# Ordering the Scalar and Vector engines' PSUM reads of the projection results in the GAT kernel's prologue

A Trainium2 kernel in raw Bass, reviewed for correctness before it was run.

## The reference

~~~python
import numpy as np
import jax
import jax.numpy as jnp
def _softmax(x, axis=-1):
    return jax.nn.softmax(x, axis=axis)
def _gelu(x):
    return jax.nn.gelu(x, approximate=True)
def _silu(x):
    return jax.nn.silu(x)
def _sigmoid(x):
    return jax.nn.sigmoid(x)
def _layernorm(x, axis=-1, eps=1e-05):
    m = jnp.mean(x, axis=axis, keepdims=True)
    v = jnp.var(x, axis=axis, keepdims=True)
    return (x - m) / jnp.sqrt(v + eps)
def _scatter_add(tgt, idx, src, axis=0):
    return tgt.at[idx].add(src)
def _segment_sum(src, seg, n):
    return jax.ops.segment_sum(src, seg, n)
kernel_name = 'mk_adj_resnorm_d1_adj_r2_649efa'
def setup_inputs(seed: int=0):
    np.random.seed(seed)
    _w = jnp.asarray
    def _rec_inputs():
        import jax
        import jax.numpy as jnp
        _gk = jax.random.key(seed)
        x = -0.000929 + 1 * jax.random.normal(jax.random.fold_in(_gk, 1), (8192, 128), jnp.float32)
        _w = (1.0 + jnp.arange(8192, dtype=jnp.float32)) ** (-0.5)
        _w = _w / _w.mean()
        _pij = jnp.clip(0.00195312 * _w[:, None] * _w[None, :], 0.0, 1.0)
        _a = jax.random.uniform(jax.random.fold_in(_gk, 2), (8192, 8192)) < _pij
        _af = _a.astype(jnp.float32)
        adj = _af
        return (x, adj)
    x, adj = _rec_inputs()
    def _L0_gnn_setup():
        import jax, jax.numpy as jnp
        import numpy as np
        N, IN_DIM, OUT_DIM, HEADS = (2048, 128, 128, 4)
        D_K = OUT_DIM // HEADS
        NEG_SLOPE = 0.2
        key = jax.random.key(seed)
        k1, k2, k3, k4, k5 = jax.random.split(key, 5)
        H = jax.random.normal(k1, (N, IN_DIM), dtype=jnp.float32)
        A = jax.random.randint(k2, (N, N), 0, 2).astype(jnp.float32)
        W = jax.random.normal(k3, (OUT_DIM, IN_DIM), dtype=jnp.float32) * (1.0 / np.sqrt(IN_DIM))
        a_l = jax.random.normal(k4, (HEADS, D_K), dtype=jnp.float32) * 0.1
        a_r = jax.random.normal(k5, (HEADS, D_K), dtype=jnp.float32) * 0.1
        return {'H': H, 'A': A, 'W': W, 'a_l': a_l, 'a_r': a_r}
    _L0_gnn_all = _L0_gnn_setup()
    _L0_gnn_in = {k: v for k, v in _L0_gnn_all.items() if k in ('W', 'a_l', 'a_r')}
    del _L0_gnn_all
    return {'x': x, 'adj': adj, 'L0_gnn_W': _L0_gnn_in['W'], 'L0_gnn_a_l': _L0_gnn_in['a_l'], 'L0_gnn_a_r': _L0_gnn_in['a_r']}
def reference(x, adj, L0_gnn_W, L0_gnn_a_l, L0_gnn_a_r):
    import jax
    import jax.numpy as jnp
    def _L0_gnn_ref(H, A, W, a_l, a_r):
        import jax, jax.numpy as jnp
        import numpy as np
        N, IN_DIM, OUT_DIM, HEADS = (2048, 128, 128, 4)
        D_K = OUT_DIM // HEADS
        NEG_SLOPE = 0.2
        n = H.shape[0]
        A_tilde = A + jnp.eye(n, dtype=A.dtype)
        mask = A_tilde > 0
        Wh = (H @ W.T).reshape(n, HEADS, D_K)
        score_l = jnp.einsum('nhd,hd->nh', Wh, a_l)
        score_r = jnp.einsum('nhd,hd->nh', Wh, a_r)
        e = score_l[:, :, None] + score_r.T[None, :, :]
        e = jnp.where(e >= 0, e, NEG_SLOPE * e)
        e = jnp.where(mask[:, None, :], e, -jnp.inf)
        alpha = jax.nn.softmax(e, axis=2)
        out = jnp.einsum('nhm,mhd->nhd', alpha, Wh).reshape(n, OUT_DIM)
        return jax.nn.elu(out)
    x = _layernorm(x + _L0_gnn_ref(x, adj, L0_gnn_W, L0_gnn_a_l, L0_gnn_a_r), axis=-1)
    return x
_drawn_inputs = setup_inputs
def setup_inputs(seed=0):
    import zlib
    import numpy as np
    out = dict(_drawn_inputs(seed))
    spreads = {}
    factors = {}
    for name, (base, spread) in spreads.items():
        noise = np.random.default_rng([zlib.crc32(name.encode()), seed]).standard_normal(out[name].shape)
        drawn = base * np.exp(spread * noise) if base else spread * noise
        out[name] = jnp.asarray(drawn.astype(out[name].dtype))
    for name, factor in factors.items():
        out[name] = (out[name] * factor).astype(out[name].dtype)
    return out
~~~

## The kernel before

This version failed with a data race:

~~~text
PsumBankConflict: PSUM bank conflict (core 0): Activation READ(psum) and the earlier DVE READ(psum) both use PSUM bank 2, partitions 0-31, and nothing orders them: the earlier instruction is DVE instruction #10 and engine Activation is only synchronized with DVE instructions through #7. Two engines may not access one 2048-byte PSUM bank within the same 32-partition quadrant at the same time, reads included and whether or not their bytes overlap (here partitions 0-127 on DVE and 0-127 on Activation): the bank is one single-ported RAM per partition and the hardware does not arbitrate. On trn2 the NEFF runs to completion and NRT reports TRAINIUM_NC_ERROR_TYPE_PSUM_COLLISION (NRT_EXEC_COMPLETED_WITH_ERR, code 1004), a colliding read can return corrupted data and a colliding Activation or DVE write is mostly dropped; measured for every pairing of a PE write, an Activation read or write and a DVE read or write in one block, clean across quadrants and across banks. Order the two with a semaphore wait, or put them on different banks. (neuron-cc's scheduler fences such pairs, in a pass concourse does not run; Tile serializes the accesses to each PSUM bank.)
Prior Instruction I-43146 : DVE TensorTensor out=[dt.float32@acache_set+4096:[[16384, 128], [1, 4], [16, 4]]] in=[dt.float32@psum_set+1152:[[3584, 128], [512, 2], [136, 2], [1, 4]], dt.float32@fac_set+4:[[8, 128], [1, 4], [0, 4]]] op=AluOpType.mult  update:S[lc_done]++1
[cut]
~~~

Parts that the change does not touch are left out, as marked.

~~~python
import numpy as np
import concourse.bass as bass
from concourse import mybir
from contextlib import ExitStack
def gat_kernel(nc, x, adj, W, a_l, a_r, out):
    fp32, bf16, fp8, i16, i32 = mybir.dt.float32, mybir.dt.bfloat16, mybir.dt.float8e4, mybir.dt.int16, mybir.dt.int32
    ALU, ACT, AX = mybir.AluOpType, mybir.ActivationFunctionType, mybir.AxisListType
    P = 128
    N, D = x.shape
    H, DK = a_l.shape
    SLOPE, EPS = 0.2, 1e-5
    NT = N // P
    SUB = 8
    HALF = SUB * P
    CHUNK = 2 * HALF
    NC = N // CHUNK
    JC = 2 * SUB
    STEPS = NT // 2
    BITS = 4
    QUADS = NT // BITS
    E = DK + 1
    S3 = 3 * E
    VW = 2 * S3
    WH = H * DK + 2 * H
    XG = NT // 4
    G = 8
    NG = NT // G
    EVERY_STEPS = STEPS // NG
    BIG = 2.0 ** 100
    BIT_VALUE = [2.0 ** -6, 2.0 ** -5, 2.0 ** -3, 2.0]
    FACTOR = [0.125 / v for v in BIT_VALUE]
    UNITS = [[(0, half, 2 * pair + u) for u in range(2)] for half in range(2) for pair in range(2)]
    UNITS += [[(c, u, h) for u in range(2)] for c in range(1, NC) for h in range(H)]
    PASSES = len(UNITS)
    JUST_MADE = 2
    Q = PASSES * STEPS
    WHERE = [(w, s) for w in range(PASSES) for s in range(STEPS)]
    def narrow(w):
        return UNITS[w][0][2] != UNITS[w][1][2]
    BLOCKS = [(0, half, m) for half in range(2) for m in range(QUADS)] + [(c, half, m) for c in range(1, NC) for m in range(QUADS) for half in range(2)]
    NB = len(BLOCKS)
    BLOCK_NO = {b: n for n, b in enumerate(BLOCKS)}
    AHEAD = 2
    FIRST_TURNS = {0: 2, 1: 3, 2: 4, 4: 5, 6: 6, 7: 7, 9: 8, 11: 9, 13: 10, 15: 11, 17: 12, 19: 13, 21: 14, 23: 15}
# ... lines 45 to 51 left out
    TURNED = [turned_at(q) for q in range(Q)]
# ... lines 53 to 68 left out
    ON_VECTOR = [0]
    for q in range(Q):
        ON_VECTOR.append(ON_VECTOR[q] + (on_vector(q) > 0))
    FINISHED = [(1, range(0, SUB)), (3, range(SUB, JC))] + [(4 * c + 3, range(JC)) for c in range(1, NC)]
    ROWS_DONE = [sum(len(js) for _, js in FINISHED[:e]) for e in range(len(FINISHED) + 1)]
    BR, CR, VR, VS, AH = 6, 3, 4, 3, 3
    ITEMS = 4 * SUB
    PB = 512 // S3
    FIRST_BANKS = ITEMS // 2 // PB
    IN_BANK = [PB] * (FIRST_BANKS + 1) + [PB - 1] * 3
    BANKS = len(IN_BANK)
    START = [sum(IN_BANK[:b]) for b in range(BANKS)]
    PLACE = [(b, k) for b in range(BANKS) for k in range(IN_BANK[b])]
    assert len(PLACE) == ITEMS
    ctx = ExitStack()
    with ctx:
        def sb(name, shape, dt):
            return ctx.enter_context(nc.sbuf_tensor(name, shape, dt))
        def sem(name):
            return ctx.enter_context(nc.semaphore(name))
        l_dram = nc.dram_tensor("l_scratch", [NC, H, JC, P], fp32, kind="Internal").ap()
        v_dram = nc.dram_tensor("v_scratch", [H, P, NT, VW], bf16, kind="Internal").ap()
# ... lines 91 to 124 left out
        VF = 2 * G * 2 * E
# ... lines 126 to 128 left out
        WHOLE = 4 * QUADS * HALF // 4
# ... lines 130 to 141 left out
        psum = ctx.enter_context(nc.psum_tensor("psum", [P, BANKS, 512], fp32))
        trp = ctx.enter_context(nc.psum_tensor("trp", [P, HALF // 2], fp32))
# ... lines 144 to 146 left out
        x_in = [sem(f"x_in{s}") for s in range(4)]
        x_tr, x_copied, wh_done, wh_copied = sem("x_tr"), sem("x_copied"), sem("wh_done"), sem("wh_copied")
        sc_done, lc_done = sem("sc_done"), sem("lc_done")
        l_tr, l_copied, l_stored, l_back, lrw_done = sem("l_tr"), sem("l_copied"), sem("l_stored"), sem("l_back"), sem("lrw_done")
        rmax1_done, rmax_done, rtab_done, dr_done = sem("rmax1_done"), sem("rmax_done"), sem("rtab_done"), sem("dr_done")
# ... lines 152 to 161 left out
        var_done, vrs_done, nmr_done, y_ready, y_stored = (sem(s) for s in ("var_done", "vrs_done", "nmr_done", "y_ready", "y_stored"))
        block = ctx.enter_context(nc.Block())
        def wait(eng, s, value):
            if not (isinstance(value, int) and value <= 0):
                eng.wait_ge(s, value)
        def rows_of(c, half):
            return slice(c * CHUNK + half * HALF, c * CHUNK + (half + 1) * HALF)
        @block.sync
        def _(sp):
            def load_x(g):
                wait(sp, x_tr, g - 3)
                sp.dma_start(xs[:, g % 4], x[g * 4 * P:(g + 1) * 4 * P, :].rearrange("(j p) d -> p j d", p=P)).then_inc(x_in[g % 4], 16)
            def load_block(n, parts=range(2)):
                c, half, m = BLOCKS[n]
                wait(sp, tr_done, n - 1)
                for part in parts:
                    rows = adj[rows_of(c, half), m * BITS * P:(m + 1) * BITS * P][part * HALF // 2:(part + 1) * HALF // 2]
                    sp.dma_start(abuf[:, n % 2, part * SUB // 2:(part + 1) * SUB // 2],
                                 rows.rearrange("(j p) m -> p j m", p=P)).then_inc(a_loaded[n % 2], 16)
            def store_l(c):
                sp.wait_ge(l_copied, c + 1)
                sp.dma_start(l_dram[c].rearrange("h j p -> (h j) p"), l_t[0:H * JC, c]).then_inc(l_stored, 16)
            def load_lrow(w):
                if w >= 2:
                    sp.wait_ge(cmp_act, (w - 1) * STEPS)
                    sp.wait_ge(cmp_dve, ON_VECTOR[(w - 1) * STEPS])
                c, half, h = UNITS[w][0]
                if narrow(w):
                    src = l_dram[c:c + 1, h:h + 2, half * SUB:(half + 1) * SUB].rearrange("o u j n -> o u (j n)").to_broadcast([P, 2, HALF])
                    sp.dma_start(lrow[:, w % 2], src).then_inc(lrow_in[w % 2], 16)
                else:
                    src = l_dram[c:c + 1, h].rearrange("o j n -> o (j n)").to_broadcast([P, CHUNK])
                    sp.dma_start(lrow[:, w % 2].rearrange("p u n -> p (u n)"), src).then_inc(lrow_in[w % 2], 16)
            def load_v(q):
                w, s = WHERE[q]
                h = UNITS[w][0][2]
                sp.wait_ge(mm_done, q - VR + 1)
                if q == JUST_MADE * STEPS:
                    sp.wait_ge(v_rest, JUST_MADE * NG)
                    for n in range(JUST_MADE * NG - VS, JUST_MADE * NG):
                        sp.wait_ge(v_out[n % VS], 16 * (n // VS + 1))
                if narrow(w):
                    sp.dma_start(vring[:, q % VR], v_dram[h:h + 2, :, 2 * s:2 * s + 2].rearrange("u q t w -> q u (t w)")).then_inc(v_in[q % VR], 16)
                else:
                    sp.dma_start(vring[:, q % VR, 0], v_dram[h, :, 2 * s:2 * s + 2].rearrange("q t w -> q (t w)")).then_inc(v_in[q % VR], 16)
            def store_v(n):
                h, g = 2 * (n // NG), n % NG
                sp.wait_ge(v_lo, n + 1)
                sp.dma_start(v_dram[h:h + 2, :, G * g:G * g + G].rearrange("u q t w -> q u (t w)"),
                             vt[:, n % VS].rearrange("q u t b e -> q u (t b e)")).then_inc(v_out[n % VS], 16)
            def as_bytes(rows, c, half, s):
                return rows[rows_of(c, half), :].rearrange("(j s w) d -> s w j d", s=2, w=P // 2)[s]
            def load_xr(c, half):
                for s in range(2):
                    sp.dma_start(zz[s::2, half * SUB:(half + 1) * SUB], as_bytes(x, c, half, s)).then_inc(xr_in, 16)
            def store_y(c, half, rows_done):
                sp.wait_ge(y_ready, rows_done)
                for s in range(2):
                    sp.dma_start(as_bytes(out, c, half, s), zz[s::2, half * SUB:(half + 1) * SUB]).then_inc(y_stored, 16)
            sp.dma_start(w_nat[:, :], W[:, :]).then_inc(w_in, 16)
            sp.dma_start(acol[:, 0:1], a_l.rearrange("h (k o) -> (h k) o", o=1)).then_inc(a_in, 16)
            sp.dma_start(acol[:, 1:2], a_r.rearrange("h (k o) -> (h k) o", o=1)).then_inc(a_in, 16)
            for g in range(XG):
                load_x(g)
                if g in (5, 8, 11, 14):
                    load_block((g - 5) // 6, [(g - 5) // 3 % 2])
            store_l(0)
            sp.wait_ge(l_stored, 16)
            load_lrow(0)
            load_xr(0, 0)
            for c in range(1, NC):
                store_l(c)
            loaded, turned = 2, AHEAD
            for q in range(Q):
                w, s = WHERE[q]
                while loaded < NB and loaded - 1 <= turned:
                    load_block(loaded)
                    loaded += 1
                if w < JUST_MADE and s % EVERY_STEPS == 1:
                    store_v(q // EVERY_STEPS)
                if JUST_MADE * STEPS <= q + VR - 1 < Q:
                    load_v(q + VR - 1)
                turned += len(TURNED[q])
                if s == 3 and w + 1 < PASSES:
                    if w == 0:
                        sp.wait_ge(l_stored, 16 * NC)
                    load_lrow(w + 1)
                if w == 2 and s == 4:
                    sp.wait_ge(v_lo, JUST_MADE * NG)
                    load_xr(0, 1)
                if w == 2 and s == 22:
                    store_y(0, 0, ROWS_DONE[1])
                if w % 4 == 0 and w > 0:
                    c = w // 4
                    if s == 24:
                        for half in range(2):
                            if (c - 1, half) != (0, 0):
                                store_y(c - 1, half, ROWS_DONE[c + 1])
                    if s == 28:
                        sp.wait_ge(y_stored, 32 * 2 * c)
                        for half in range(2):
                            load_xr(c, half)
            assert loaded == NB
            for half in range(2):
                store_y(NC - 1, half, ROWS_DONE[-1])
            sp.wait_ge(y_stored, 32 * 2 * NC)
        @block.tensor
        def _(pe):
            pe.wait_ge(consts, 1)
            pe.wait_ge(w_in, 16)
            nc.tensor.transpose(psum[:, BANKS - 1, 0:P], w_nat[:, :], identf[:, :]).then_inc(w_tr, 1)
            pe.wait_ge(ablk_done, 1)
            nc.tensor.matmul(psum[:, BANKS - 2, 0:2 * H], w_nat[:, :], ablk[:, :], start=True, stop=True).then_inc(wa_done, 1)
            pe.wait_ge(wt_done, 2)
            def turn_x(g):
                pe.wait_ge(x_in[g % 4], 16 * (g // 4 + 1))
                wait(pe, x_copied, g - 1)
                for j in range(4):
                    last = nc.tensor.transpose(psum[:, g % 2, j * P:(j + 1) * P], xs[:, g % 4, j], identf[:, :])
                last.then_inc(x_tr, 1)
            def project(g):
                pe.wait_ge(x_copied, g + 1)
                wait(pe, wh_copied, 2 * (g - 1))
                wait(pe, lc_done, g - 1)
                for j in range(4):
                    last = nc.tensor.matmul(psum[:, 2 + 2 * (g % 2) + j // 2, (j % 2) * WH:(j % 2 + 1) * WH], x_t[:, g % 2, j], w_t[:, :],
                                            start=(j % 2 == 0), stop=True, skip_group_check=True)
                last.then_inc(wh_done, 1)
            def turn_l(c):
                pe.wait_ge(lc_done, 4 * (c + 1))
                nc.tensor.transpose(psum[0:H * JC, BANKS - 1, 0:P], lcols[:, c], identf[:, :]).then_inc(l_tr, 1)
            def turn_l_back(c):
                pe.wait_ge(l_copied, c + 1)
                nc.tensor.transpose(psum[:, BANKS - 1, P + c * H * JC:P + (c + 1) * H * JC], l_t[0:H * JC, c],
                                    identf[0:H * JC, 0:H * JC]).then_inc(l_back, 1)
            def turn_block(n):
                pe.wait_ge(a_loaded[n % 2], 32 * (n // 2 + 1))
                wait(pe, evac_done, n)
                for k in range(BITS):
                    for j in range(SUB):
                        block_hi = abuf[:, n % 2, j, k * P:(k + 1) * P].bitcast(bf16)[:, 1::2]
                        last = nc.tensor.matmul(trp[:, j * P // 2:(j + 1) * P // 2], block_hi, pack[:, k], start=(k == 0 and j == 0), stop=True,
                                                skip_group_check=True)
                last.then_inc(tr_done, 1)
            for g in range(XG + 1):
                if g < XG:
                    turn_x(g)
                if g > 0:
                    project(g - 1)
                if g > 4 and g % 4 == 1:
                    turn_l(g // 4 - 1)
                if g > 4 and g % 4 == 2:
                    turn_l_back(g // 4 - 1)
                if g == 13:
                    pe.wait_ge(pack_made, 1)
                    turn_block(0)
            turn_block(1)
            turn_l(NC - 1)
            turn_l_back(NC - 1)
            def step(q):
                w, s = WHERE[q]
                opened = set()
                def product(mask, u, j, b, values):
                    bank, at = PLACE[(b * 2 + u) * SUB + j]
                    opening = s == 0 and bank not in opened
                    if opening:
                        opened.add(bank)
                        wait(pe, bank_free, BANKS * (w - 1) + bank + 1)
                    return nc.tensor.matmul(psum[:, bank, at * S3:(at + 1) * S3], mask[:, j * P:(j + 1) * P], values,
                                            start=opening, stop=True, skip_group_check=True)
                def values(u, i, b):
                    if w < JUST_MADE:
                        return vt[:, q // EVERY_STEPS % VS, u, 2 * (s % EVERY_STEPS) + i, b]
                    at = i * VW + b * S3
                    return vring[:, q % VR, u if narrow(w) else 0, at:at + S3]
                ORDER = [(i, u, j) for i in range(2) for u in range(2) for j in range(SUB)]
                if s == 0:
                    ORDER = [(i, u, j) for u in range(2) for j in range(SUB) for i in range(2)]
                if w < JUST_MADE:
                    pe.wait_ge(v_lo, q // EVERY_STEPS + 1)
                else:
                    pe.wait_ge(v_in[q % VR], 16 * ((q - JUST_MADE * STEPS) // VR + 1))
                pe.wait_ge(b_ready, q + 1)
                for i, u, j in ORDER:
                    last = product(bmask[:, q % BR, u, i], u, j, 0, values(u, i, 0))
                last.then_inc(half_done, 1)
                for n in TURNED[q]:
                    turn_block(n)
                pe.wait_ge(c_ready, q + 1)
                for i, u, j in ORDER:
                    last = product(cmask[:, q % CR, u, i], u, j, 1, values(u, i, 1))
                last.then_inc(mm_done, 1)
            pe.wait_ge(wh_copied, 2 * XG)
            pe.wait_ge(lc_done, XG)
            pe.wait_ge(lrw_done, NC)
            for q in range(Q):
                step(q)
        @block.scalar
        def _(act):
            def copy_wh(g):
                act.wait_ge(wh_done, g + 1)
                if g == 0:
                    act.wait_ge(ones_set, 4)
                for b in range(2):
                    at = G * (g // 2) + g % 2 + 4 * b
                    both = psum[:, 2 + 2 * (g % 2) + b, 0:2 * WH].rearrange("p (t w) -> p t w", w=WH)[:, :, 0:H * DK]
                    nc.scalar.copy(wh[:, at:at + 3:2].rearrange("p t (h e) -> p t h e", e=E)[:, :, :, 0:DK],
                                   both.rearrange("p t (h d) -> p t h d", d=DK)).then_inc(wh_copied, 1)
            def copy_l(c):
                act.wait_ge(l_back, c + 1)
                nc.scalar.copy(lrw[:, c].rearrange("p h j -> p (h j)"),
                               psum[:, BANKS - 1, P + c * H * JC:P + (c + 1) * H * JC]).then_inc(lrw_done, 1)
            def evacuate(n):
                c, half, m = BLOCKS[n]
                act.wait_ge(tr_done, n + 1)
                if c == 0 and half == 1:
                    act.wait_ge(uu_done, 2)
                    act.wait_ge(v_prod, NG + 1)
                if c == 1:
                    act.wait_ge(v_prod, JUST_MADE * NG)
                if c > 1:
                    act.wait_ge(c_ready, last_reader(c - 2, half, m) + 1)
                nc.scalar.copy(acache[:, c % 2, half, m].bitcast(i16), trp[:, :]).then_inc(evac_done, 1)
            def part(n, e, src, done):
                nc.scalar.copy(vt[:, n % VS].rearrange("p u t b e -> p (u t b) e")[:, :, e:e + E], src).then_inc(done, 1)
            def highest(n):
                act.wait_ge(v_prod, n + 1)
                if n >= VS:
                    act.wait_ge(v_out[n % VS], 16 * (n // VS))
                    act.wait_ge(mm_done, EVERY_STEPS * (n - VS + 1))
                part(n, 0, vf, v_hi)
            def middle(n):
                act.wait_ge(v_rest, n + 1)
                part(n, E, vr, v_mid)
            def compare(q):
                w, s = WHERE[q]
                if s == 0:
                    act.wait_ge(lrow_in[w % 2], 16 * (w // 2 + 1))
                if q == 0:
                    act.wait_ge(rtab_done, 1)
                wait(act, half_done, q - BR + 1)
                wait(act, c_ready, q - BR + 1)
                todo = compares(w)
                for i, u in todo[:len(todo) - on_vector(q)]:
                    h = UNITS[w][u or 0][2]
                    if narrow(w):
                        to, rows = bmask[:, q % BR, u, i], lrow[:, w % 2, u]
                    else:
                        to, rows = bmask[:, q % BR, :, i], lrow[:, w % 2]
                    last = nc.scalar.activation(to, rows, ACT.Relu, bias=rtab[:, 2 * s + i, H + h:H + h + 1], scale=BIG, saturate=False)
                last.then_inc(cmp_act, 1)
            def elu_exp(w):
                act.wait_ge(mn_done, w + 1)
                nc.scalar.activation(em[:, :, :], em[:, :, :], ACT.Exp).then_inc(em_done, 1)
            def normalise(e, js):
                act.wait_ge(nmr_done, e + 1)
                for j in js:
                    nc.scalar.activation(zz[:, j], zz[:, j], ACT.Identity, bias=nmr[:, j:j + 1], scale=vrs[:, j:j + 1]).then_inc(y_ready, 1)
            for g in range(XG):
                copy_wh(g)
                if g > 4 and g % 4 == 2:
                    copy_l(g // 4 - 1)
                if g == 13:
                    evacuate(0)
            act.wait_ge(dr_done, 1)
            for b, scale in enumerate((1.0, SLOPE)):
                nc.scalar.activation(vv[:, :, :, b], dr[:, :, :], ACT.Exp, scale=scale).then_inc(vv_done, 1)
            copy_l(NC - 1)
            evacuate(1)
            compare(0)
            highest(0)
            compare(1)
            middle(0)
            compare(2)
            highest(1)
            for q in range(Q):
                w, s = WHERE[q]
                if q + AH < Q:
                    compare(q + AH)
                if q > 0:
                    for n in TURNED[q - 1]:
                        evacuate(n)
                if q == 2:
                    act.wait_ge(um_done, 1)
                    for b in range(2):
                        nc.scalar.activation(uu[:, :, b].rearrange("p c h j -> p c (h j)"), um[:, b], ACT.Exp).then_inc(uu_done, 1)
                if q % EVERY_STEPS == 1 and q // EVERY_STEPS + 1 < JUST_MADE * NG:
                    middle(q // EVERY_STEPS + 1)
                if q % EVERY_STEPS == 3 and q // EVERY_STEPS + 2 < JUST_MADE * NG:
                    highest(q // EVERY_STEPS + 2)
                if s == 5 and w > 0:
                    elu_exp(w - 1)
                for e, (done, js) in enumerate(FINISHED):
                    if w == done + 1 and 13 <= s < 13 + len(js) // 2:
                        normalise(e, js[2 * (s - 13):2 * (s - 13) + 2])
            elu_exp(PASSES - 1)
            normalise(len(FINISHED) - 1, FINISHED[-1][1])
        @block.vector
        def _(dve):
            dve.wait_ge(consts_zero, 1)
            dve.wait_ge(a_in, 32)
            for h in range(H):
                last = nc.vector.tensor_copy(ablk[h * DK:(h + 1) * DK, h:h + H + 1:H], acol[h * DK:(h + 1) * DK, :])
            last.then_inc(ablk_done, 1)
            dve.wait_ge(w_tr, 1)
            nc.vector.tensor_copy(w_t[:, 0:H * DK], psum[:, BANKS - 1, 0:P]).then_inc(wt_done, 1)
            dve.wait_ge(wa_done, 1)
            nc.vector.tensor_copy(w_t[:, H * DK:WH], psum[:, BANKS - 2, 0:2 * H]).then_inc(wt_done, 1)
            dve.wait_ge(consts, 1)
            dve.wait_ge(fac_set, 2 * BITS)
            def make_pack(k):
                for s in range(2):
                    rows = slice(64 * s, 64 * s + 64)
                    nc.vector.tensor_scalar(pack[rows, k], identf[rows, rows], float(8 << k << 8 * s), None, ALU.mult)
                    last = nc.vector.tensor_scalar(diag[rows, k], identf[rows, rows], float(8 << k << 8 * s), None, ALU.mult)
                if k == BITS - 1:
                    last.then_inc(pack_made, 1)
            def copy_x(g):
                dve.wait_ge(x_tr, g + 1)
                wait(dve, wh_done, g - 1)
                by_tile = fac[:, 0].rearrange("p (t o) -> p t o", o=1).to_broadcast([P, 4, P])
                nc.vector.tensor_tensor(x_t[:, g % 2], psum[:, g % 2, :].rearrange("p (t n) -> p t n", n=P), by_tile, ALU.mult).then_inc(x_copied, 1)
            def copy_scores(g):
                dve.wait_ge(wh_done, g + 1)
                both = psum[:, 2 + 2 * (g % 2):4 + 2 * (g % 2), 0:2 * WH].rearrange("p b (t w) -> p b t w", w=WH)
                by_tile = fac[:, 1].rearrange("p (b t o) -> p b t o", t=2, o=1)
                at = G * (g // 2) + g % 2
                to = sc.rearrange("p (g b t i) w -> p g i b t w", b=2, t=2, i=2)[:, g // 2, g % 2]
                nc.vector.tensor_tensor(to, both[:, :, :, H * DK:WH], by_tile.to_broadcast([P, 2, 2, 2 * H]), ALU.mult).then_inc(sc_done, 1)
                cols = lcols[:, g // 4].rearrange("p (h g b t) -> p g b t h", g=4, b=2, t=2)[:, g % 4]
                nc.vector.tensor_tensor(cols, both[:, :, :, H * DK:H * DK + H], by_tile.to_broadcast([P, 2, 2, H]), ALU.mult).then_inc(lc_done, 1)
            def copy_l(c):
                dve.wait_ge(l_tr, c + 1)
                nc.vector.tensor_copy(l_t[0:H * JC, c].rearrange("p (w s) -> p s w", s=2),
                                      psum[0:H * JC, BANKS - 1, 0:P].rearrange("p (s w) -> p s w", s=2)).then_inc(l_copied, 1)
            for g in range(XG + 1):
                if g < XG:
                    copy_x(g)
                if g > 0:
                    copy_scores(g - 1)
                if g > 4 and g % 4 == 1:
                    copy_l(g // 4 - 1)
                if g % 4 == 3:
                    make_pack(g // 4)
            dve.wait_ge(sc_done, XG)
            r_all = sc[:, :, H:2 * H]
            nc.vector.tensor_reduce(rmax1[:, :], r_all.rearrange("p t h -> p h t"), AX.X, ALU.max).then_inc(rmax1_done, 1)
            nc.vector.tensor_scalar(rtab[:, :, 0:H], r_all, -1.0, None, ALU.mult)
            nc.vector.tensor_scalar(rtab[:, :, H:2 * H], r_all, BIG, None, ALU.mult).then_inc(rtab_done, 1)
            copy_l(NC - 1)
            dve.wait_ge(rmax_done, 1)
            r_top = rmax.rearrange("p (o h) -> p o h", o=1).to_broadcast([P, NT, H])
            nc.vector.tensor_tensor(dr[:, :, :], r_all, r_top, ALU.subtract).then_inc(dr_done, 1)
            nc.vector.memset(epsc[:, 0:JC], EPS)
            nc.vector.memset(epsc[:, JC:2 * JC], -0.5)
            def weigh(n):
                h, g = 2 * (n // NG), n % NG
                if n == 0:
                    dve.wait_ge(wh_copied, 2 * XG)
                    dve.wait_ge(vv_done, 2)
                wait(dve, v_rest, n)
                wait(dve, v_hi, n)
                w4 = wh[:, G * g:G * g + G, h * E:(h + 2) * E].rearrange("p t (u e) -> p u t e", e=E)
                v5 = vf.rearrange("p (u t b) e -> p u t b e", u=2, b=2)
                for b in range(2):
                    vb = vv[:, G * g:G * g + G, h:h + 2, b].rearrange("p t (u o) -> p u t o", o=1).to_broadcast([P, 2, G, E])
                    last = nc.vector.tensor_tensor(v5[:, :, :, b], w4, vb, ALU.mult)
                last.then_inc(v_prod, 1)
            def rest(n):
                dst = vt[:, n % VS].rearrange("p u t b e -> p (u t b) e")
                dve.wait_ge(v_hi, n + 1)
                wait(dve, v_mid, n)
                wait(dve, v_lo, n)
                nc.vector.tensor_tensor(vr, vf, dst[:, :, 0:E], ALU.subtract).then_inc(v_rest, 1)
            def lowest(n):
                dst = vt[:, n % VS].rearrange("p u t b e -> p (u t b) e")
                dve.wait_ge(v_mid, n + 1)
                nc.vector.tensor_tensor(dst[:, :, 2 * E:S3], vr, dst[:, :, E:2 * E], ALU.subtract).then_inc(v_lo, 1)
            def make_uu_exponents():
                dve.wait_ge(lrw_done, NC)
                top = rmax.rearrange("p (o h q) -> p o h q", o=1, q=1).to_broadcast([P, NC, H, JC])
                nc.vector.tensor_tensor(tl, lrw, top, ALU.add).then_inc(tl_done, 1)
                dve.wait_ge(tl_done, 1)
                tl_c = tl.rearrange("p c h j -> p c (h j)")
                nc.vector.tensor_scalar(um[:, 0], tl_c, 1.0 - SLOPE, 0.0, ALU.mult, ALU.min)
                nc.vector.tensor_scalar(um[:, 1], tl_c, SLOPE - 1.0, 0.0, ALU.mult, ALU.min).then_inc(um_done, 1)
            def words(ap):
                return ap.bitcast(i32)
            def adj_words(q):
                w, s = WHERE[q]
                c, half, _ = UNITS[w][0]
                m = 2 * (s // EVERY_STEPS)
                if narrow(w):
                    pair = words(acache[:, c % 2, half, m:m + 2].rearrange("p i n -> p (i n)"))
                    return pair.rearrange("p (o n) -> p o n", o=1).to_broadcast([P, 2, HALF // 2])
                return words(acache[:, c % 2, :, m:m + 2].rearrange("p u i n -> p u (i n)"))
            def mask_words(mask):
                return words(mask.rearrange("p u i n -> p u (i n)"))
            def add_diagonal(c, k):
                half, m = k // 2, 4 * c + k
                dve.wait_ge(evac_done, BLOCK_NO[c, half, m] + 1)
# ... lines 563 to 774 left out
_INS = ['x', 'adj', 'L0_gnn_W', 'L0_gnn_a_l', 'L0_gnn_a_r']
_OUTS = [((8192, 128), 'float32')]
def kernel(**inputs):
# ... lines 778 to 783 left out
    for name in _INS:
        a = _np.ascontiguousarray(inputs[name])
        arrays[f"in_{name}_dram"] = a
        args.append(nc.dram_tensor(f"in_{name}_dram", a.shape, _mybir.dt.from_np(a.dtype), kind="ExternalInput").ap())
    for i, (shape, dtype) in enumerate(_OUTS):
        dt = _mybir.dt.from_np(_np.dtype(dtype))
        args.append(nc.dram_tensor(f"out_{i}_dram", shape, dt, kind="ExternalOutput").ap())
# ... lines 791 to 795 left out
~~~

## The change

In the prologue, TensorE projects four row tiles at a time into two PSUM banks. VectorE takes the score columns from those banks and ScalarE takes the `Wh` columns. The change makes ScalarE's `copy_wh(g)` wait for `lc_done`, which VectorE raises after its second read of group g, instead of for the projection itself. The two engines then read a bank pair one after the other, while the alternate bank pair keeps TensorE working ahead.

~~~diff
--- before.py
+++ after.py
@@ -358,9 +358,9 @@
                 step(q)
         @block.scalar
         def _(act):
             def copy_wh(g):
-                act.wait_ge(wh_done, g + 1)
+                act.wait_ge(lc_done, g + 1)
                 if g == 0:
                     act.wait_ge(ones_set, 4)
                 for b in range(2):
                     at = G * (g // 2) + g % 2 + 4 * b
~~~

## The check

The check is the build for the chip, then a run in the instruction-level simulator with its race detector on. The run must end, and the outputs must be finite and agree with the reference within bounds. The ways it can end:

A. it passes
B. a data race: two accesses to the same memory (SBUF, PSUM or DRAM) that nothing orders, a PSUM bank conflict among them
C. a semaphore race: a wait that different increments can meet, or an increment or clear that is not ordered with a wait and can change what the wait sees
D. deadlock or hang: instructions wait on each other for ever, whether the build finds the cycle, the simulator stops, or the run times out
E. NaN or inf turns up in an output or on the way
F. wrong values: finite, but they differ from the reference by more than the check allows
G. a read of memory that was never written or still holds another tile's data, or an access out of bounds
H. the build refuses the kernel: no space, an operand or instruction that the hardware rules do not allow, or a check of the builder such as low-precision accumulation
I. the chip stops the program with an error

## The review, before the run

Constants: NT=64, XG=16, NC=4, H·JC=64, S3=99, so BANKS=7. Banks 0-1 hold x transposes, 2-5 hold projections, 6 holds the `l` transposes, and `trp` is the eighth bank.

**Changed wait, banks 2-5.** `copy_scores(g)` waits `wh_done` g+1, reads twice, and the second read raises `lc_done`. `act.wait_ge(lc_done, g + 1)` therefore follows both reads and, transitively, the matmuls. `project(g)` waits `wh_copied` 2(g-1) and `lc_done` g-1, so both readers of group g-2 are finished before the pair is reused. The reported conflict is closed. No new cycle arises here, because VectorE's reads of group g need only `project(g)`, which waits for ScalarE's copies only up to group g-2.

**Safe in the prologue:**
- Banks 0-1: `wait(pe, x_copied, g - 1)` covers the reader two groups back.
- `xs` slots: `wait(sp, x_tr, g - 3)` covers the group four back.
- `x_t`: `wait(dve, wh_done, g - 1)` covers its reader.
- Bank 5: the early `wa` read is covered by `wt_done` 2.
- `lc_done` has one incrementing engine. `a_in` is waited at its full 32.
- Shapes and dtypes are untouched by the change.

**Bank 6, least trusted.** `turn_l(c)` writes columns 0:128 on partitions 0-63. VectorE reads them, `turn_l_back(c)` writes columns 128+64c onward, and ScalarE's `copy_l(c)` reads those. The bytes that ScalarE reads never overlap those that `turn_l` writes, but the bank and quadrants do. The Trainium skill's PSUM page says two engines on one bank × quadrant collide whatever the columns.

The question is what orders ScalarE's `copy_l(0)` before TensorE's `turn_l(1)`:
- ScalarE at g=6 runs `copy_wh(6)` and then `copy_l(0)`, which raises `lrw_done`.
- TensorE at g=9 runs `project(8)`, waiting `wh_copied` 14. The 14th increment is the second copy of `copy_wh(6)`, the instruction just before `copy_l(0)`.
- `turn_l(1)` then waits only `lc_done` 8, which is VectorE's.
- `lrw_done` is waited on by TensorE only after the whole prologue.

VectorE and SP take nothing from ScalarE in this stretch, so there is no transitive path either. TensorE is one ScalarE instruction short. The ACT read and PE write of bank 6 are unordered, in quadrants 0 and 1. The pattern repeats for `copy_l(1)` against `turn_l(2)`, where `wh_copied` 22 ends at `copy_wh(10)`. A detector that credits a wait only with the increment that meets its value reports this at TensorE's g=9. The old report's "only synchronized with DVE instructions through #7" suggests that kind of accounting.

**Then a cycle.** At g=13 TensorE does `pe.wait_ge(pack_made, 1)`. VectorE raises it in `make_pack(3)`, called by `if g % 4 == 3` at g=15. To get there VectorE must pass `copy_x(14)`, which waits `x_tr` 15. TensorE has issued only `turn_x(0)` to `turn_x(13)`, so `x_tr` is 14, and `turn_x(14)` stands behind the wait. Both engines stop for ever, and no shown line raises `pack_made` elsewhere. The old version failed at group 0 and never reached this point.

So the kernel should not pass, and the question is which fault shows first. The bank 6 conflict comes at g=9, before the hang at g=13. The hang is first only if the detector credits a wait with later increments already made. That could happen here: the adjacency load issued after x group 8 may delay `turn_x(9)` until `copy_wh(7)` is done.

**Main loop.** `trp` is guarded by `tr_done` and `evac_done`. Product banks wait on `bank_free`, whose increments are in omitted code. Execution should not get this far, so numerics there do not decide the result.

Chances: A 2%, B 62%, C 2%, D 31%, E 0.5%, F 1%, G 1%, H 0.5%, I 0%.

Forecast: B

## The result

The version failed with a data race.

~~~text
PsumBankConflict: PSUM bank conflict (core 0): PE WRITE(psum) and the earlier Activation READ(psum) both use PSUM bank 6, partitions 0-31, and nothing orders them: the earlier instruction is Activation instruction #15 and engine PE is only synchronized with Activation instructions through #14. Two engines may not access one 2048-byte PSUM bank within the same 32-partition quadrant at the same time, reads included and whether or not their bytes overlap (here partitions 0-127 on Activation and 0-63 on PE): the bank is one single-ported RAM per partition and the hardware does not arbitrate. On trn2 the NEFF runs to completion and NRT reports TRAINIUM_NC_ERROR_TYPE_PSUM_COLLISION (NRT_EXEC_COMPLETED_WITH_ERR, code 1004), a colliding read can return corrupted data and a colliding Activation or DVE write is mostly dropped; measured for every pairing of a PE write, an Activation read or write and a DVE read or write in one block, clean across quadrants and across banks. Order the two with a semaphore wait, or put them on different banks. (neuron-cc's scheduler fences such pairs, in a pass concourse does not run; Tile serializes the accesses to each PSUM bank.)
Prior Instruction I-40511 : ACT TensorCopy wait:S[l_back]>=1 out=[dt.float32@acache_set+4352:[[16384, 128], [1, 64]]] in=[dt.float32@psum_set+3200:[[3584, 128], [1, 64]]]  update:S[lrw_done]++1
Current Instruction I-1626 :  PE Matmult wait:S[lc_done]>=8 out=[dt.float32@psum_set+3072:[[3584, 64], [1, 128]]] in=[dt.float32@identf_set:[[128, 128], [1, 128]], dt.float32@acache_set+4160:[[16384, 128], [1, 64]]] start_tensor_calc=True stop_tensor_calc=True is_transpose=True tile_size=(128, 64) tile_position=(0, 0)  update:S[l_tr]++1
~~~

## The repair

A later version passed the same check. Against the failing version:

~~~diff
--- before.py
+++ after.py
@@ -283,18 +283,19 @@
                 pe.wait_ge(x_copied, g + 1)
                 wait(pe, wh_copied, 2 * (g - 1))
                 wait(pe, lc_done, g - 1)
                 for j in range(4):
                     last = nc.tensor.matmul(psum[:, 2 + 2 * (g % 2) + j // 2, (j % 2) * WH:(j % 2 + 1) * WH], x_t[:, g % 2, j], w_t[:, :],
                                             start=(j % 2 == 0), stop=True, skip_group_check=True)
                 last.then_inc(wh_done, 1)
             def turn_l(c):
                 pe.wait_ge(lc_done, 4 * (c + 1))
+                wait(pe, lrw_done, c)
                 nc.tensor.transpose(psum[0:H * JC, BANKS - 1, 0:P], lcols[:, c], identf[:, :]).then_inc(l_tr, 1)
             def turn_l_back(c):
                 pe.wait_ge(l_copied, c + 1)
                 nc.tensor.transpose(psum[:, BANKS - 1, P + c * H * JC:P + (c + 1) * H * JC], l_t[0:H * JC, c],
                                     identf[0:H * JC, 0:H * JC]).then_inc(l_back, 1)
             def turn_block(n):
                 pe.wait_ge(a_loaded[n % 2], 32 * (n // 2 + 1))
                 wait(pe, evac_done, n)
                 for k in range(BITS):
@@ -495,20 +496,20 @@
                 nc.vector.tensor_copy(l_t[0:H * JC, c].rearrange("p (w s) -> p s w", s=2),
                                       psum[0:H * JC, BANKS - 1, 0:P].rearrange("p (s w) -> p s w", s=2)).then_inc(l_copied, 1)
             for g in range(XG + 1):
                 if g < XG:
                     copy_x(g)
                 if g > 0:
                     copy_scores(g - 1)
                 if g > 4 and g % 4 == 1:
                     copy_l(g // 4 - 1)
-                if g % 4 == 3:
-                    make_pack(g // 4)
+                if g % 2 == 1 and g < 2 * BITS:
+                    make_pack(g // 2)
             dve.wait_ge(sc_done, XG)
             r_all = sc[:, :, H:2 * H]
             nc.vector.tensor_reduce(rmax1[:, :], r_all.rearrange("p t h -> p h t"), AX.X, ALU.max).then_inc(rmax1_done, 1)
             nc.vector.tensor_scalar(rtab[:, :, 0:H], r_all, -1.0, None, ALU.mult)
             nc.vector.tensor_scalar(rtab[:, :, H:2 * H], r_all, BIG, None, ALU.mult).then_inc(rtab_done, 1)
             copy_l(NC - 1)
             dve.wait_ge(rmax_done, 1)
             r_top = rmax.rearrange("p (o h) -> p o h", o=1).to_broadcast([P, NT, H])
             nc.vector.tensor_tensor(dr[:, :, :], r_all, r_top, ALU.subtract).then_inc(dr_done, 1)
~~~

## Which parts matter

Each of these was run through the same check:

- only the part of the repair at lines 292 to 292 (from `nc.tensor.transpose(psum[0:H * JC, BANKS - 1, 0:P], lcols[:, c], ident`) of the failing version: deadlocked ("DeadlockException: Deadlock detected! / simulate(): machine quiescent with 22 timeline(s) still parked — deadlock: /   core 0 I-1686: parked on SemWait { wait: SyncWait { sync_type: semaphore, id: 145, ant_name: Some("pack_made"), wait_mode: sem_ge_imm, wait_value: Some(1), wait_reg: None }, receive_overhead_ns: 12 }")
- only the part of the repair at lines 504 to 505 (from `if g % 4 == 3:`) of the failing version: failed with a data race, as before

## Why

**The fault.** PSUM bank 6 (`BANKS - 1`) has, among its users, two whose columns are apart but whose quadrants are shared. `turn_l(c)` writes `psum[0:H * JC, BANKS - 1, 0:P]`. ScalarE's `copy_l(c)` reads `psum[:, BANKS - 1, P + c * H * JC:P + (c + 1) * H * JC]`. Nothing makes TensorE's `turn_l(c)` wait for ScalarE's `copy_l(c - 1)`.

The tool text pins the pair. `S[l_back]>=1` and `psum_set+3200` (6·512 + 128) give ScalarE's `copy_l(0)`. `S[lc_done]>=8` and `psum_set+3072` give `turn_l(1)`.

In code order, ScalarE's trip g=6 runs `copy_wh(6)` and then `copy_l(0)`. Seven trips of two copies make 14 copies, and `copy_l(0)` is the fifteenth. TensorE's trip g=9 runs `turn_x(9)`, `project(8)`, `turn_l(1)`. `project(8)` executes `wait(pe, wh_copied, 2 * (g - 1))` with value 14, which is met by the last copy before `copy_l(0)`. This agrees with the tool's #15 against #14, if waits are not numbered as instructions.

`turn_l(1)` itself waits only on `lc_done`, a VectorE semaphore. VectorE waits for nothing from ScalarE in this loop, and neither does SP, whose `x_in` loads TensorE also waits for, so no indirect path exists. `lrw_done` is waited on by TensorE only after the prologue.

**The change under review.** Its own aim was met: the bank 2 conflict of the earlier report did not recur, and the run reached TensorE's g=9. The bank 6 lines were the same before the change. The earlier version stopped before reaching them.

**What removes it.** `wait(pe, lrw_done, c)` in `turn_l` makes TensorE wait until c ScalarE copies have completed. For c=0 it is skipped; for c=1, 2 and 3 it covers the preceding `copy_l`. This is a real ordering by completion, so it cures the race. The waits close no cycle: `copy_l(0)` needs `copy_wh(6)`, hence `lc_done` 7, hence `project(6)` in TensorE's g=7, well before g=9. The run with this part alone reported no race. It reached the `pack_made` wait, which stands after `turn_l(2)` in g=13, so two of the repaired pairs were passed.

**The second fault.** That run then deadlocked on `pack_made`. TensorE waits in trip g=13, after `turn_x(13)`. The increment is in VectorE's `make_pack(3)`, which `if g % 4 == 3` places at g=15. VectorE's g=14 comes first, and `copy_x(14)` there waits for `x_tr` 15. `turn_x(14)` stands behind TensorE's wait, so `x_tr` stays at 14. The `make_pack` part of the repair moves `make_pack(3)` to g=7 and breaks the cycle. It has no bearing on the race: alone, it left the data race. Both parts were needed to pass.

**Not settled.** No text is shown for the race in that second partial run, nor for which other engines were parked in the deadlock.

## On a chip

It could do harm: the Trainium skill's PSUM page says that a TensorE write and a ScalarE read overlapping in one bank and quadrant raise a collision error and can corrupt the read, even at disjoint columns. The damaged data would be the `lrw` values of the earlier chunk. Whether the two would overlap in time is not shown, since the matmuls of `project(8)` stand between `wh_copied` 14 and `turn_l(1)`. The `pack_made` cycle does not depend on timing, so this version would also stop there on a chip.

## The review in hindsight

The forecast B was right, and the place it named was the one the tool reported: ScalarE's `copy_l(0)` against TensorE's `turn_l(1)` in bank 6.

The deciding step was to ask what orders readers across chunks by bank instead of by bytes, and then to count: "waiting `wh_copied` 14. The 14th increment is the second copy of `copy_wh(6)`, the instruction just before `copy_l(0)`." It also ruled out an indirect path by checking what VectorE and SP wait for.

The `pack_made` cycle was found as well, and the partial run later confirmed it. The review ordered the two faults correctly by TensorE's trips, g=9 before g=13. Its doubt about whether the detector would credit later increments was a matter the code could not settle; the wording "only synchronized with DVE instructions through #7" in the earlier report was the best evidence and pointed the right way. No real flaw shows in the argument.

## What to carry to other kernels

When a conflict report is fixed at one PSUM bank, list every engine that touches each other bank and ask what orders each pair, including uses whose columns never overlap. Compare the value of each wait with the position of the instruction to be covered: a count met one instruction too early does not cover that instruction. A race report ends the run, so also trace the waits beyond it, placing the holder of each semaphore in code order, since a deadlock can stand behind the race.
